# Perceiver block in raw Bass: cross-attention streamed over 98 context tiles, then quantised self-attention and binarised FFN, with hand-written semaphores on five engines

A Trainium2 kernel in raw Bass, reviewed for correctness before it was run.

## The reference

~~~python
import numpy as np
import jax
import jax.numpy as jnp
def _softmax(x, axis=-1):
    return jax.nn.softmax(x, axis=axis)
def _gelu(x):
    return jax.nn.gelu(x, approximate=True)
def _silu(x):
    return jax.nn.silu(x)
def _sigmoid(x):
    return jax.nn.sigmoid(x)
def _layernorm(x, axis=-1, eps=1e-05):
    m = jnp.mean(x, axis=axis, keepdims=True)
    v = jnp.var(x, axis=axis, keepdims=True)
    return (x - m) / jnp.sqrt(v + eps)
def _scatter_add(tgt, idx, src, axis=0):
    return tgt.at[idx].add(src)
def _segment_sum(src, seg, n):
    return jax.ops.segment_sum(src, seg, n)
kernel_name = 'mk_perceiver_d1_seqx_r4_af3934'
def setup_inputs(seed: int=0):
    np.random.seed(seed)
    _w = jnp.asarray
    def _rec_inputs():
        import jax
        import jax.numpy as jnp
        _rk = jax.random.key(seed)
        x = -0.0002928 + 1 * jax.random.normal(jax.random.fold_in(_rk, 1), (1, 128, 256), jnp.float32)
        _lenS = 128 - jax.random.randint(jax.random.fold_in(_rk, 7), (1,), 0, max(1, 128 // 4) + 1, jnp.int32)
        _lenS2 = 12544 - jax.random.randint(jax.random.fold_in(_rk, 8), (1,), 0, max(1, 12544 // 4) + 1, jnp.int32)
        _ctx_1024P = jax.random.normal(jax.random.fold_in(_rk, 11), (1, 16, 256), jnp.float32)
        _ctx_1024c = jax.random.dirichlet(jax.random.fold_in(_rk, 511), 0.3 * jnp.ones((16,), jnp.float32), (1, 12544))
        _ctx_1024t = jnp.einsum('bsk,bkd->bsd', _ctx_1024c, _ctx_1024P)
        _ctx_1024t = _ctx_1024t * jax.lax.rsqrt(jnp.mean(jnp.square(_ctx_1024t)) + 1e-12) * 0.953939
        ctx_1024 = -1.39393e-06 + 0.999914 * (_ctx_1024t + 0.3 * jax.random.normal(jax.random.fold_in(_rk, 611), (1, 12544, 256), jnp.float32))
        return (x, ctx_1024)
    x, ctx_1024 = _rec_inputs()
    def _L0_xattn_setup():
        import jax, jax.numpy as jnp
        import numpy as np
        D_MODEL = 256
        NUM_HEADS = 16
        HEAD_DIM = D_MODEL // NUM_HEADS
        SCALE = HEAD_DIM ** (-0.5)
        BIAS_LEN = 128
        ROPE_BASE = 10000.0
        LN_EPS = 1e-05
        def _layernorm(x, gamma, beta):
            mu = jnp.mean(x, axis=-1, keepdims=True)
            var = jnp.mean(jnp.square(x - mu), axis=-1, keepdims=True)
            return (x - mu) * jax.lax.rsqrt(var + LN_EPS) * gamma + beta
        def _rope(x, cos, sin):
            half = HEAD_DIM // 2
            c = cos[None, None, :, :]
            s = sin[None, None, :, :]
            x_even, x_odd = (x[..., :half], x[..., half:])
            return jnp.concatenate([x_even * c - x_odd * s, x_even * s + x_odd * c], axis=-1)
        def _temporal_bias(L_q, L_kv):
            pos = jnp.arange(BIAS_LEN, dtype=jnp.float32)
            dist = jnp.abs(pos[None, :] - pos[:, None])
            bias = jnp.exp(-dist * 0.1) - dist * 0.05
            if L_q <= BIAS_LEN and L_kv <= BIAS_LEN:
                return bias[:L_q, :L_kv]
            return jax.image.resize(bias, (L_q, L_kv), method='bilinear')
        key = jax.random.key(seed)
        ks = jax.random.split(key, 8)
        B, Lq, Lkv = (8, 128, 128)
        return {'decoder_hidden': jax.random.normal(ks[0], (B, Lq, D_MODEL), jnp.float32), 'encoder_output': jax.random.normal(ks[1], (B, Lkv, D_MODEL), jnp.float32), 'Wqkv': jax.random.normal(ks[2], (3 * D_MODEL, D_MODEL), jnp.float32) * 0.02, 'Wout': jax.random.normal(ks[3], (D_MODEL, D_MODEL), jnp.float32) * 0.02, 'b_out': jnp.zeros((D_MODEL,), jnp.float32), 'Wgate': jax.random.normal(ks[4], (D_MODEL, D_MODEL), jnp.float32) * 0.02, 'b_gate': jnp.zeros((D_MODEL,), jnp.float32), 'gamma': jnp.ones((D_MODEL,), jnp.float32), 'beta': jnp.zeros((D_MODEL,), jnp.float32)}
    _L0_xattn_all = _L0_xattn_setup()
    _L0_xattn_in = {k: v for k, v in _L0_xattn_all.items() if k in ('Wqkv', 'Wout', 'b_out', 'Wgate', 'b_gate', 'gamma', 'beta')}
    del _L0_xattn_all
    def _L0_attn_setup():
        import jax, jax.numpy as jnp
        import numpy as np
        EPS_RMS = 1e-06
        EPS_Q = 1e-05
        def rmsnorm(x, g):
            var = jnp.mean(x * x, axis=-1, keepdims=True)
            return g * (x * jax.lax.rsqrt(var + EPS_RMS))
        def activation_quant(x):
            scale = 127.0 / jnp.clip(jnp.max(jnp.abs(x), axis=-1, keepdims=True), EPS_Q)
            y = jnp.clip(jnp.round(x * scale), -128, 127) / scale
            return x + jax.lax.stop_gradient(y - x)
        def weight_quant(w):
            s = jnp.clip(jnp.mean(jnp.abs(w)), EPS_Q)
            y = jnp.clip(jnp.round(w / s), -1, 1) * s
            return w + jax.lax.stop_gradient(y - w)
        def bitlinear(x, w, g):
            xq = activation_quant(rmsnorm(x, g))
            wq = weight_quant(w)
            return jnp.einsum('btc,oc->bto', xq, wq)
        key = jax.random.key(seed)
        ks = jax.random.split(key, 5)
        B, T, C = (2, 512, 256)
        std = 1.0 / np.sqrt(C)
        inp = {'x': jax.random.normal(ks[0], (B, T, C), jnp.float32), 'wq': jax.random.normal(ks[1], (C, C), jnp.float32) * std, 'wk': jax.random.normal(ks[2], (C, C), jnp.float32) * std, 'wv': jax.random.normal(ks[3], (C, C), jnp.float32) * std, 'wo': jax.random.normal(ks[4], (C, C), jnp.float32) * std, 'gq': jnp.ones((C,), jnp.float32), 'gk': jnp.ones((C,), jnp.float32), 'gv': jnp.ones((C,), jnp.float32), 'go': jnp.ones((C,), jnp.float32)}
        return inp
    _L0_attn_all = _L0_attn_setup()
    _L0_attn_in = {k: v for k, v in _L0_attn_all.items() if k in ('wq', 'wk', 'wv', 'wo', 'gq', 'gk', 'gv', 'go')}
    del _L0_attn_all
    def _L0_ffn_setup():
        import jax, jax.numpy as jnp
        import numpy as np
        def _binarize(w):
            alpha = jax.lax.stop_gradient(jnp.mean(jnp.abs(w), axis=1, keepdims=True))
            bw = alpha * jnp.sign(w)
            return w + jax.lax.stop_gradient(bw - w)
        key = jax.random.key(seed)
        k1, k2, k3, k4, k5 = jax.random.split(key, 5)
        D, H = (256, 1024)
        x = jax.random.normal(k1, (64, 196, D), dtype=jnp.float32)
        w1 = jax.random.normal(k2, (H, D), dtype=jnp.float32) * 0.02
        b1 = jax.random.normal(k3, (H,), dtype=jnp.float32) * 0.02
        w2 = jax.random.normal(k4, (D, H), dtype=jnp.float32) * 0.02
        b2 = jax.random.normal(k5, (D,), dtype=jnp.float32) * 0.02
        return {'x': x, 'w1': w1, 'b1': b1, 'w2': w2, 'b2': b2}
    _L0_ffn_all = _L0_ffn_setup()
    _L0_ffn_in = {k: v for k, v in _L0_ffn_all.items() if k in ('w1', 'b1', 'w2', 'b2')}
    del _L0_ffn_all
    return {'x': x, 'ctx_1024': ctx_1024, 'L0_xattn_Wqkv': _L0_xattn_in['Wqkv'], 'L0_xattn_Wout': _L0_xattn_in['Wout'], 'L0_xattn_b_out': _L0_xattn_in['b_out'], 'L0_xattn_Wgate': _L0_xattn_in['Wgate'], 'L0_xattn_b_gate': _L0_xattn_in['b_gate'], 'L0_xattn_gamma': _L0_xattn_in['gamma'], 'L0_xattn_beta': _L0_xattn_in['beta'], 'L0_attn_wq': _L0_attn_in['wq'], 'L0_attn_wk': _L0_attn_in['wk'], 'L0_attn_wv': _L0_attn_in['wv'], 'L0_attn_wo': _L0_attn_in['wo'], 'L0_attn_gq': _L0_attn_in['gq'], 'L0_attn_gk': _L0_attn_in['gk'], 'L0_attn_gv': _L0_attn_in['gv'], 'L0_attn_go': _L0_attn_in['go'], 'L0_ffn_w1': _L0_ffn_in['w1'], 'L0_ffn_b1': _L0_ffn_in['b1'], 'L0_ffn_w2': _L0_ffn_in['w2'], 'L0_ffn_b2': _L0_ffn_in['b2']}
def reference(x, ctx_1024, L0_xattn_Wqkv, L0_xattn_Wout, L0_xattn_b_out, L0_xattn_Wgate, L0_xattn_b_gate, L0_xattn_gamma, L0_xattn_beta, L0_attn_wq, L0_attn_wk, L0_attn_wv, L0_attn_wo, L0_attn_gq, L0_attn_gk, L0_attn_gv, L0_attn_go, L0_ffn_w1, L0_ffn_b1, L0_ffn_w2, L0_ffn_b2):
    import jax
    import jax.numpy as jnp
    def _L0_xattn_ref(decoder_hidden, encoder_output, Wqkv, Wout, b_out, Wgate, b_gate, gamma, beta):
        import jax, jax.numpy as jnp
        import numpy as np
        D_MODEL = 256
        NUM_HEADS = 16
        HEAD_DIM = D_MODEL // NUM_HEADS
        SCALE = HEAD_DIM ** (-0.5)
        BIAS_LEN = 128
        ROPE_BASE = 10000.0
        LN_EPS = 1e-05
        def _layernorm(x, gamma, beta):
            mu = jnp.mean(x, axis=-1, keepdims=True)
            var = jnp.mean(jnp.square(x - mu), axis=-1, keepdims=True)
            return (x - mu) * jax.lax.rsqrt(var + LN_EPS) * gamma + beta
        def _rope(x, cos, sin):
            half = HEAD_DIM // 2
            c = cos[None, None, :, :]
            s = sin[None, None, :, :]
            x_even, x_odd = (x[..., :half], x[..., half:])
            return jnp.concatenate([x_even * c - x_odd * s, x_even * s + x_odd * c], axis=-1)
        def _temporal_bias(L_q, L_kv):
            pos = jnp.arange(BIAS_LEN, dtype=jnp.float32)
            dist = jnp.abs(pos[None, :] - pos[:, None])
            bias = jnp.exp(-dist * 0.1) - dist * 0.05
            if L_q <= BIAS_LEN and L_kv <= BIAS_LEN:
                return bias[:L_q, :L_kv]
            return jax.image.resize(bias, (L_q, L_kv), method='bilinear')
        B, L_q, _ = decoder_hidden.shape
        L_kv = encoder_output.shape[1]
        residual = decoder_hidden
        q_in = _layernorm(decoder_hidden, gamma, beta)
        kv_in = _layernorm(encoder_output, gamma, beta)
        q = q_in @ Wqkv[:D_MODEL].T
        k = kv_in @ Wqkv[D_MODEL:2 * D_MODEL].T
        v = kv_in @ Wqkv[2 * D_MODEL:].T
        q = q.reshape(B, L_q, NUM_HEADS, HEAD_DIM).transpose(0, 2, 1, 3)
        k = k.reshape(B, L_kv, NUM_HEADS, HEAD_DIM).transpose(0, 2, 1, 3)
        v = v.reshape(B, L_kv, NUM_HEADS, HEAD_DIM).transpose(0, 2, 1, 3)
        L = max(L_q, L_kv)
        inv_freq = 1.0 / ROPE_BASE ** (jnp.arange(0, HEAD_DIM, 2, dtype=jnp.float32) / HEAD_DIM)
        freqs = jnp.arange(L, dtype=jnp.float32)[:, None] * inv_freq[None, :]
        cos, sin = (jnp.cos(freqs), jnp.sin(freqs))
        q = _rope(q, cos[:L_q], sin[:L_q])
        k = _rope(k, cos[:L_kv], sin[:L_kv])
        scores = jnp.einsum('bhqd,bhkd->bhqk', q, k) * SCALE
        scores = scores + _temporal_bias(L_q, L_kv)[None, None, :, :]
        attn = jax.nn.softmax(scores, axis=-1)
        attended = jnp.einsum('bhqk,bhkd->bhqd', attn, v)
        attended = attended.transpose(0, 2, 1, 3).reshape(B, L_q, D_MODEL)
        attended = attended @ Wout.T + b_out
        gate = jax.nn.sigmoid(attended @ Wgate.T + b_gate)
        output = gate * attended + (1.0 - gate) * residual
        return output
    def _L0_attn_ref(x, wq, wk, wv, wo, gq, gk, gv, go):
        import jax, jax.numpy as jnp
        import numpy as np
        EPS_RMS = 1e-06
        EPS_Q = 1e-05
        def rmsnorm(x, g):
            var = jnp.mean(x * x, axis=-1, keepdims=True)
            return g * (x * jax.lax.rsqrt(var + EPS_RMS))
        def activation_quant(x):
            scale = 127.0 / jnp.clip(jnp.max(jnp.abs(x), axis=-1, keepdims=True), EPS_Q)
            y = jnp.clip(jnp.round(x * scale), -128, 127) / scale
            return x + jax.lax.stop_gradient(y - x)
        def weight_quant(w):
            s = jnp.clip(jnp.mean(jnp.abs(w)), EPS_Q)
            y = jnp.clip(jnp.round(w / s), -1, 1) * s
            return w + jax.lax.stop_gradient(y - w)
        def bitlinear(x, w, g):
            xq = activation_quant(rmsnorm(x, g))
            wq = weight_quant(w)
            return jnp.einsum('btc,oc->bto', xq, wq)
        B, T, C = x.shape
        n_head = 16
        head_dim = C // n_head
        q = bitlinear(x, wq, gq).reshape(B, T, n_head, head_dim).transpose(0, 2, 1, 3)
        k = bitlinear(x, wk, gk).reshape(B, T, n_head, head_dim).transpose(0, 2, 1, 3)
        v = bitlinear(x, wv, gv).reshape(B, T, n_head, head_dim).transpose(0, 2, 1, 3)
        att = jnp.einsum('bhqd,bhkd->bhqk', q, k) * (1.0 / np.sqrt(head_dim))
        causal = jnp.tril(jnp.ones((T, T), dtype=bool))
        att = jnp.where(causal[None, None], att, -jnp.inf)
        att = jax.nn.softmax(att, axis=-1)
        y = jnp.einsum('bhqk,bhkd->bhqd', att, v)
        y = y.transpose(0, 2, 1, 3).reshape(B, T, C)
        return bitlinear(y, wo, go)
    def _L0_ffn_ref(x, w1, b1, w2, b2):
        import jax, jax.numpy as jnp
        import numpy as np
        def _binarize(w):
            alpha = jax.lax.stop_gradient(jnp.mean(jnp.abs(w), axis=1, keepdims=True))
            bw = alpha * jnp.sign(w)
            return w + jax.lax.stop_gradient(bw - w)
        bw1 = _binarize(w1)
        h = jnp.einsum('bsd,hd->bsh', x, bw1) + b1
        h = jax.nn.gelu(h, approximate=False)
        bw2 = _binarize(w2)
        out = jnp.einsum('bsh,dh->bsd', h, bw2) + b2
        return out
    x = x + _L0_xattn_ref(_layernorm(x, axis=-1), ctx_1024, L0_xattn_Wqkv, L0_xattn_Wout, L0_xattn_b_out, L0_xattn_Wgate, L0_xattn_b_gate, L0_xattn_gamma, L0_xattn_beta)
    x = x + _L0_attn_ref(_layernorm(x, axis=-1), L0_attn_wq, L0_attn_wk, L0_attn_wv, L0_attn_wo, L0_attn_gq, L0_attn_gk, L0_attn_gv, L0_attn_go)
    x = x + _L0_ffn_ref(_layernorm(x, axis=-1), L0_ffn_w1, L0_ffn_b1, L0_ffn_w2, L0_ffn_b2)
    return x
_drawn_inputs = setup_inputs
def setup_inputs(seed=0):
    import zlib
    import numpy as np
    out = dict(_drawn_inputs(seed))
    spreads = {'L0_xattn_b_out': (0.0, 0.1),
     'L0_xattn_b_gate': (0.0, 0.385),
     'L0_xattn_gamma': (1.0, 0.6),
     'L0_xattn_beta': (0.0, 0.63),
     'L0_attn_gq': (1.0, 0.2),
     'L0_attn_gk': (1.0, 0.2),
     'L0_attn_gv': (1.0, 0.2),
     'L0_attn_go': (1.0, 0.2)}
    factors = {'L0_xattn_Wgate': 6.38, 'L0_ffn_b1': 8.0, 'L0_ffn_b2': 4.792}
    for name, (base, spread) in spreads.items():
        noise = np.random.default_rng([zlib.crc32(name.encode()), seed]).standard_normal(out[name].shape)
        drawn = base * np.exp(spread * noise) if base else spread * noise
        out[name] = jnp.asarray(drawn.astype(out[name].dtype))
    for name, factor in factors.items():
        out[name] = (out[name] * factor).astype(out[name].dtype)
    return out
~~~

## The kernel

A first version; none has passed the check yet.

The kernel streams 12544 context tokens in tiles of 128 through LayerNorm, K/V projection, RoPE, scores and exp. Numerators and denominators accumulate in one PSUM bank, under a precomputed upper bound on the scores instead of a running maximum. Split fp16 products keep near-fp32 accuracy, and the temporal bias rides in 12 extra contraction rows. The gate, BitNet attention and binarised FFN then run serially in the SBUF space that the context tiles leave behind.

~~~python
from contextlib import ExitStack
import numpy as np
import concourse.bass as bass
from concourse import mybir
F32 = mybir.dt.float32
F16 = mybir.dt.float16
BF16 = mybir.dt.bfloat16
ALU = mybir.AluOpType
ACT = mybir.ActivationFunctionType
AX_X = mybir.AxisListType.X
RMAX = bass.bass_isa.ReduceOp.max
P = 128
D = 256
C = D // P
H = 16
HD = D // H
PAIRS = H // 2
T = 12544 // P
SRC = 4
KROWS = 96 + 3 * SRC
VW = 32
HID = 1024
HC = HID // P
RING = 4
X_SCALE = 16.0
W_SCALE = 32.0
S_SCALE = 16.0
LN_EPS = 1e-5
RMS_EPS = 1e-6
ROUND = 12582912.0
NEG = -1e30
class Steps:
    def __init__(self, sem, names):
        self.sem, self.names, self.n = sem, names.split(), 0
    def mark(self, ins, name):
        assert self.names[self.n] == name, (self.names[self.n], name)
        self.n += 1
        ins.then_inc(self.sem, 1)
    def wait(self, eng, name):
        eng.wait_ge(self.sem, self.names.index(name) + 1)
DVE_STEPS = """ones vt0 vt idb betab wg kvhi kvlo x_st x_mv x_va res x2_st x2_mv x2_va xq xqT crow ck qb qc qs qr
    qhi qhi2 qlo qhat qhats qsq qn wsq wf csq cf kbnd bnd bmax nbias
    osb rden att attc attT ae aeT z e1 gate dd dg x1 l1_st l1_mv l1_va h
    wab wabs ws ws2 wr wt0 wt1 wtern ab1 ab2 alpha1 alpha2
    rva hn rn mx mxc rsc sc cod0 cod1 cod codT tw q3 qkT0 qbd0 qkT1 qbd1 vv0 vv
    sm smx smd pT osb2 rden2 y yva yn yrn ymx ymxc yrsc ysc ycod0 ycod1 ycod ycodT ytw yo x2
    l2_st l2_mv l2_va l2 l2T oa ob out"""
ACT_STEPS = "ez sg1 sg2 hsq ex ysq ge"
PE_STEPS = """crow xqT q qT bnd oT attT ae aeT z wsum alpha1 alpha2
    codT q3 qkT0 qkT1 sc pT o2 oT2 ycodT yo l2T hid out"""
POOL_STEPS = "mhalf x_rs x2_rs roots bmax l1_rs h_rs y_rs l2_rs"
FIRST, LOOP0, LOOP1, LAST = -6, 4, 92, T + 1
def halves_swapped(ap):
    return ap.rearrange("p (h u e) -> p h u e", u=2, e=8)[:, :, ::-1, :]
def by_pair(ap):
    return ap.rearrange("p (a n) -> p a n", a=PAIRS)
def over_heads(ap):
    return ap.to_broadcast([P, H, HD])
def perceiver_block(nc, A, out):
    with ExitStack() as ctx:
        def sb(name, shape, dt=F32):
            return ctx.enter_context(nc.sbuf_tensor(name, shape, dt))
        def ps(name, shape, dt=F32):
            return ctx.enter_context(nc.psum_tensor(name, shape, dt))
        def sem(name):
            return ctx.enter_context(nc.semaphore(name))
        ctx_sb = sb("ctx_sb", [P, T, D])
        rope = sb("rope", [P, T, 2 * HD])
        mstat = sb("mstat", [P, RING, 6])
        mv = sb("mv", [P, RING, 2])
        va = sb("va", [P, RING, 1])
        rs = sb("rs", [P, RING, 1])
        xn = sb("xn", [P, 2, D])
        xsplit = sb("xsplit", [P, 2, 2, D], F16)
        xT = sb("xT", [P, 2, 4, P], F16)
        kb = sb("kb", [P, 2, D])
        kc = sb("kc", [P, 2, D])
        ks = sb("ks", [P, 2, D])
        kr = sb("kr", [P, 2, D])
        kp = sb("kp", [P, 2, PAIRS, 3, 2 * HD], F16)
        khat = sb("khat", [P, RING, PAIRS * P], F16)
        vt = sb("vt", [P, RING, H, VW])
        qhat = sb("qhat", [P, RING, H * P], F16)
        pr = sb("pr", [P, 2, 2, 8 * P])
        wgs = sb("wgs", [P, C, 3 * D])
        kvh = sb("kvh", [P, C, 2 * D], F16)
        kvl = sb("kvl", [P, C, 2 * D], F16)
        cols = sb("cols", [P, 2 * C + HC])
        rows = sb("rows", [P, 7, D])
        idf = sb("idf", [P, P])
        idh = sb("idh", [P, P], F16)
        idb = sb("idb", [P, P], BF16)
        masks = sb("masks", [P, 2 + 8 + P])
        hmask = masks[:, 0:2]
        hmask8 = masks[:, 2:10]
        causal = masks[:, 10:10 + P]
        mhalf = sb("mhalf", [P, 1])
        half = sb("half", [P, 48])
        ones = sb("ones", [P, P])
        crow = sb("crow", [P, 3 * D])
        ck = sb("ck", [P, D])
        xs = sb("xs", [P, D])
        res = sb("res", [P, D])
        st = sb("st", [P, 6])
        smv = sb("smv", [P, 2])
        sva = sb("sva", [P, 1])
        srs = sb("srs", [P, 1])
        tT = sb("tT", [P, C, P])
        qr = sb("qr", [P, D])
        norms = sb("norms", [P, 3 * H])
        roots = sb("roots", [P, 3 * H])
        kbnd = sb("kbnd", [P, H])
        bnd = sb("bnd", [P, H])
        bmx = sb("bmx", [P, 2])
        nbias = sb("nbias", [P, 1])
        rden = sb("rden", [P, H])
        junk = sb("junk", [P, D])
        sqs = sb("sqs", [P, 1])
        mx3 = sb("mx3", [P, 3])
        mc3 = sb("mc3", [P, 3])
        ri3 = sb("ri3", [P, 3])
        sc3 = sb("sc3", [P, 3])
        tw = sb("tw", [P, 3])
        smx = sb("smx", [P, H])
        wabs = sb("wabs", [P, 4])
        wsc = sb("wsc", [P, 4])
        wsr = sb("wsr", [P, 4])
        alpha1 = sb("alpha1", [P, HC])
        flat = ctx_sb[:, :, :].rearrange("p t c -> p (t c)")
        used = [0]
        def late(n):
            used[0] += n
            assert used[0] <= T * D
            return flat[:, used[0] - n:used[0]]
        wog = late(4 * D).rearrange("p (w c n) -> p w c n", w=2, c=C)
        wat = late(8 * D).rearrange("p (w c n) -> p w c n", w=4, c=C)
        w1 = late(C * HID).rearrange("p (c n) -> p c n", c=C)
        w2 = late(HC * D).rearrange("p (c n) -> p c n", c=HC)
        LATE_TILES = used[0] // D
        watt = late(4 * D).bitcast(BF16).rearrange("p (w c n) -> p w c n", w=4, c=C)
        big = late(H * P)
        big2 = late(H * P)
        qbd = late(2 * 8 * P).rearrange("p (c h q) -> p c h q", c=C, h=8)
        qkT = late(4 * P).rearrange("p (c a q) -> p c a q", c=C, a=2)
        hidT = late(HC * P).rearrange("p (c q) -> p c q", c=HC)
        rn = late(3 * D).rearrange("p (w n) -> p w n", w=3)
        codes = late(3 * D).rearrange("p (w n) -> p w n", w=3)
        codeb = late(3 * P).bitcast(BF16).rearrange("p (w n) -> p w n", w=3)
        codeT = late(3 * P).bitcast(BF16).rearrange("p (w c q) -> p w c q", w=3, c=C)
        q3 = late(3 * D).rearrange("p (w n) -> p w n", w=3)
        vv = late(H * VW).rearrange("p (h n) -> p h n", h=H)
        osb = late(4 * P)
        att, ae, ez, ae_z, x1, hb, alpha2 = [late(D) for _ in range(7)]
        ab1 = big.rearrange("p (c n) -> p c n", c=C)
        ab2 = big2.rearrange("p (c n) -> p c n", c=HC)
        EARLY_TILE = 72
        used[0] = EARLY_TILE * D
        wqkv = late(3 * C * D).rearrange("p (c n) -> p c n", c=C)
        betab = late(C * P).rearrange("p (c n) -> p c n", c=C)
        sq = late(C * D).rearrange("p (c n) -> p c n", c=C)
        xq, qb, qc, qs = [late(D) for _ in range(4)]
        qp = late(3 * P).bitcast(F16).rearrange("p (a w n) -> p a w n", a=PAIRS, w=3)
        psS = [ps(f"psS{i}", [P, 8 * P]) for i in range(2)]
        psO = ps("psO", [P, 4 * P])
        psKV = ps("psKV", [P, 2 * D])
        psKT = ps("psKT", [P, 512])
        psXT = ps("psXT", [P, 512])
        ktv = psKT[:, :].bitcast(F16)
        xtv = psXT[:, :].bitcast(F16)
        ctx_in, w_in, rows_in, late_in, rope_in = [sem(n) for n in ("ctx_in", "w_in", "rows_in", "late_in", "rope_in")]
        tab_in = [sem(f"tab_in{k}") for k in range(RING)]
        stats_s, mv_s, va_s, rs_s = [sem(n) for n in ("stats_s", "mv_s", "va_s", "rs_s")]
        xn_s, xhi_s, xlo_s, xt_ps, xt_sb = [sem(n) for n in ("xn_s", "xhi_s", "xlo_s", "xt_ps", "xt_sb")]
        kv_ps, kb_s, v_s, kc_s, ks_s, kr_s = [sem(n) for n in ("kv_ps", "kb_s", "v_s", "kc_s", "ks_s", "kr_s")]
        khi_s, klo_s, kt_ps, kt_sb = [sem(n) for n in ("khi_s", "klo_s", "kt_ps", "kt_sb")]
        sc_ps = [sem(f"sc_ps{i}") for i in range(2)]
        ex_s = [sem(f"ex_s{i}") for i in range(2)]
        pv_s = [sem(f"pv_s{i}") for i in range(2)]
        out_s = sem("out_s")
        x1_s = sem("x1_s")
        tw_s = sem("tw_s")
        dve = Steps(sem("dve_s"), DVE_STEPS)
        act = Steps(sem("act_s"), ACT_STEPS)
        pe = Steps(sem("pe_s"), PE_STEPS)
        pool = Steps(sem("pool_s"), POOL_STEPS)
        def tile_of(t):
            return slice(t, t + 1) if isinstance(t, int) else bass.ts(t, 1)
        def slots(eng, slot):
            for t in range(FIRST, LOOP0):
                slot(t, t % RING, lambda o, t=t: (t + o) // RING)
            with eng.Fori(LOOP0 // RING, LOOP1 // RING) as i:
                for k in range(RING):
                    slot(i * RING + k, k, lambda o, k=k: i + (k + o) // RING)
            for t in range(LOOP1, LAST):
                slot(t, t % RING, lambda o, t=t: (t + o) // RING)
        def live(t):
            return not isinstance(t, int) or 0 <= t < T
        def after(eng, s, t):
            if not isinstance(t, int) or t >= 0:
                eng.wait_ge(s, t + 1)
        block = ctx.enter_context(nc.Block())
        @block.sync
        def _(sp):
            cv = A["ctx"].rearrange("(t p) c -> p t c", p=P)
            sp.dma_start(ctx_sb[:, 0:RING, :], cv[:, 0:RING, :]).then_inc(ctx_in, 16)
            sp.dma_start(rope[:], A["rope"]).then_inc(rope_in, 16)
            def tables(t, k):
                after(sp, sc_ps[1], t - RING)
                ti = tile_of(t)
                sp.dma_start(khat[96:KROWS, k, :], A["hatk"][ti].rearrange("o r n -> r (o n)")).then_inc(tab_in[k], 16)
                sp.dma_start(qhat[96:KROWS, k, :], A["biasq"][ti].rearrange("o r n -> r (o n)")).then_inc(tab_in[k], 16)
            for t in range(RING):
                tables(t, t)
            AHEAD = 5
            FULL, EARLY = T // RING, EARLY_TILE // RING
            def tokens(i):
                sp.wait_ge(ctx_in, i * 16)
                sp.dma_start(ctx_sb[:, bass.ts(i, RING), :], cv[:, bass.ts(i, RING), :]).then_inc(ctx_in, 16)
            def group_tables(i):
                for k in range(RING):
                    tables(i * RING + k, k)
            with sp.Fori(1, AHEAD + 1) as i:
                tokens(i)
            with sp.Fori(1, EARLY - AHEAD) as i:
                tokens(i + AHEAD)
                group_tables(i)
            dve.wait(sp, "nbias")
            with sp.Fori(EARLY - AHEAD, FULL - AHEAD) as i:
                tokens(i + AHEAD)
                group_tables(i)
            sp.wait_ge(ctx_in, 16 * FULL)
            sp.dma_start(ctx_sb[:, FULL * RING:T, :], cv[:, FULL * RING:T, :]).then_inc(ctx_in, 16)
            with sp.Fori(FULL - AHEAD, FULL) as i:
                group_tables(i)
            for t in range(FULL * RING, T):
                tables(t, t % RING)
            sp.wait_ge(xn_s, LATE_TILES)
            sp.dma_start(wog, A["wog"]).then_inc(late_in, 16)
            sp.dma_start(wat, A["wat"]).then_inc(late_in, 16)
            sp.dma_start(w1, A["w1T"].rearrange("(c p) n -> p c n", p=P)).then_inc(late_in, 16)
            sp.dma_start(w2, A["w2T"].rearrange("(c p) n -> p c n", p=P)).then_inc(late_in, 16)
            dve.wait(sp, "out")
            sp.dma_start(out[0], xs[:]).then_inc(out_s, 16)
            sp.wait_ge(out_s, 16)
        @block.gpsimd
        def _(g):
            g.memset(half[:], 0.5)
            pool.mark(g.memset(mhalf[:], -0.5), "mhalf")
            pool.wait(g, "mhalf")
            def rsqrt(name, step):
                dve.wait(g, step)
                pool.mark(g.tensor_tensor(srs[:], sva[:], mhalf[:], ALU.pow), name)
            rsqrt("x_rs", "x_va")
            rsqrt("x2_rs", "x2_va")
            dve.wait(g, "cf")
            pool.mark(g.tensor_tensor(roots[:], norms[:], half[:], ALU.pow), "roots")
            dve.wait(g, "bmax")
            pool.mark(g.partition_all_reduce(bmx[:, 1:2], bmx[:, 0:1], P, RMAX), "bmax")
            def slot(t, k, group):
                if live(t + 6):
                    r = (k + 6) % RING
                    after(g, va_s, t + 6)
                    after(g, xn_s, t + 6 - RING)
                    g.tensor_tensor(rs[:, r, :], va[:, r, :], mhalf[:], ALU.pow).then_inc(rs_s, 1)
                if live(t + 2):
                    b = k % 2
                    after(g, kb_s, t + 2)
                    after(g, kr_s, t)
                    if t == -2 if isinstance(t, int) else False:
                        g.wait_ge(rope_in, 16)
                    g.tensor_tensor(ks[:, b, :].rearrange("p (h u e) -> p h u e", u=2, e=8), halves_swapped(kb[:, b, :]),
                                    over_heads(rope[:, tile_of(t + 2), HD:2 * HD]).rearrange("p h (u e) -> p h u e", u=2),
                                    ALU.mult).then_inc(ks_s, 1)
            slots(g, slot)
            rsqrt("l1_rs", "l1_va")
            rsqrt("h_rs", "rva")
            rsqrt("y_rs", "yva")
            rsqrt("l2_rs", "l2_va")
        @block.scalar
        def _(a):
            a.dma_start(xs[:], A["x"][0]).then_inc(w_in, 16)
            a.dma_start(wqkv, A["wqkvT"].rearrange("(c p) n -> p c n", p=P)).then_inc(w_in, 16)
            a.dma_start(cols[:], A["cols"]).then_inc(w_in, 16)
            a.dma_start(idf[:], A["idf"]).then_inc(w_in, 16)
            a.dma_start(idh[:], A["idh"]).then_inc(w_in, 16)
            a.dma_start(masks[:], A["masks"]).then_inc(w_in, 16)
            a.dma_start(rows[:].rearrange("p w n -> p (w n)"), A["rows"].partition_broadcast(P)).then_inc(rows_in, 16)
            def slot(t, k, group):
                if live(t + 1):
                    b = (k + 1) % 2
                    after(a, kr_s, t + 1)
                    after(a, kt_ps, t - 1)
                    a.activation(kp[:, b, :, 0::2, :], by_pair(kr[:, b, :]).unsqueeze(2).to_broadcast([P, PAIRS, 2, 2 * HD]),
                                 ACT.Copy).then_inc(khi_s, 1)
                if live(t):
                    exps(t, k, 0)
                if live(t + 3):
                    b = (k + 3) % 2
                    after(a, xt_ps, t + 3)
                    after(a, kv_ps, t + 1)
                    a.activation(xT[:, b, :, :].rearrange("p j q -> p (j q)"), xtv[:, 0:4 * P], ACT.Copy).then_inc(xt_sb, 1)
                if live(t + 2):
                    r = (k + 2) % RING
                    after(a, kb_s, t + 2)
                    after(a, pv_s[1], t - 2)
                    if t == -2 if isinstance(t, int) else False:
                        dve.wait(a, "vt")
                    a.activation(vt[:, r, :, 0:HD], psKV[:, D:2 * D].rearrange("p (h e) -> p h e", h=H), ACT.Copy,
                                 scale=1.0 / (X_SCALE * W_SCALE)).then_inc(v_s, 1)
                if live(t):
                    exps(t, k, 1)
            def exps(t, k, s):
                if t == 0 if isinstance(t, int) else False:
                    dve.wait(a, "nbias")
                after(a, sc_ps[s], t)
                after(a, pv_s[s], t - 2)
                a.activation(pr[:, k % 2, s, :], psS[s][:, :], ACT.Exp, bias=nbias[:],
                             scale=1.0 / (S_SCALE * S_SCALE)).then_inc(ex_s[s], 1)
            slots(a, slot)
            dve.wait(a, "z")
            act.mark(a.activation(ez, ae_z, ACT.Exp, scale=-1.0), "ez")
            dve.wait(a, "alpha2")
            pe.wait(a, "alpha2")
            act.mark(a.activation(w1, w1, ACT.Sign), "sg1")
            act.mark(a.activation(w2, w2, ACT.Sign), "sg2")
            dve.wait(a, "h")
            act.mark(a.activation(junk[:], hb, ACT.Square, accum_out=sqs[:]), "hsq")
            dve.wait(a, "smd")
            act.mark(a.activation(big2, big, ACT.Exp, scale=HD ** -0.5), "ex")
            dve.wait(a, "y")
            act.mark(a.activation(junk[:], att, ACT.Square, accum_out=sqs[:]), "ysq")
            for c in range(HC):
                if c == 0:
                    pe.wait(a, "hid")
                ins = a.activation(hidT[:, c, :], psS[0][:, c * P:(c + 1) * P], ACT.Gelu,
                                   bias=cols[:, 2 * C + c:2 * C + c + 1], scale=alpha1[:, c:c + 1])
            act.mark(ins, "ge")
        @block.tensor
        def _(te):
            def mm(o, l, r, start, stop, **kw):
                return te.matmul(o, l, r, start=start, stop=stop, **kw)
            def turn(name, dst, src, ident):
                for c in range(C):
                    ins = te.transpose(dst[:, c * P:(c + 1) * P], src[:, c * P:(c + 1) * P], ident)
                pe.mark(ins, name)
            te.wait_ge(w_in, 16 * 6)
            dve.wait(te, "betab")
            for n0, n1 in ((0, 512), (512, 768)):
                for c in range(C):
                    ins = mm(psS[0][:, n0:n1], betab[:, c, :], wqkv[:, c, n0:n1], c == 0, c == C - 1)
            pe.mark(ins, "crow")
            dve.wait(te, "xq")
            turn("xqT", psXT, xq, idf[:])
            dve.wait(te, "xqT")
            for c in range(C):
                ins = mm(psKV[:, 0:D], tT[:, c, :], wgs[:, c, 0:D], c == 0, c == C - 1)
            pe.mark(ins, "q")
            dve.wait(te, "qlo")
            for p in range(PAIRS):
                ins = te.transpose(ktv[0:96, p * P:(p + 1) * P], qp[:, p].rearrange("p w n -> p (w n)"), idh[:])
            pe.mark(ins, "qT")
            dve.wait(te, "wsq")
            for c in range(C):
                ins = mm(psS[1][:, 0:D], ones[:], sq[:, c, :], c == 0, c == C - 1)
            pe.mark(ins, "bnd")
            def scores(t, k, s, group):
                after(te, kt_sb, t)
                te.wait_ge(tab_in[k], 32 * group(0) + 32)
                after(te, ex_s[s], t - 1)
                if t == 0 if isinstance(t, int) else False:
                    dve.wait(te, "qhats")
                    dve.wait(te, "wf")
                for p in range(4 * s, 4 * s + 4):
                    ins = mm(psS[s][:, (p % 4) * 2 * P:(p % 4 + 1) * 2 * P], khat[0:KROWS, k, p * P:(p + 1) * P],
                             qhat[0:KROWS, k, p * 2 * P:(p + 1) * 2 * P], True, True)
                ins.then_inc(sc_ps[s], 1)
            def values(t, k, s):
                after(te, v_s, t)
                after(te, ex_s[s], t)
                for g in range(2):
                    for j in range(4):
                        h = 8 * s + 4 * g + j
                        first = isinstance(t, int) and t == 0 and s == 0 and g == 0
                        ins = mm(psO[32 * j:32 * j + VW, (2 * s + g) * P:(2 * s + g + 1) * P], vt[:, k, h, :],
                                 pr[:, k % 2, s, (h % 8) * P:(h % 8 + 1) * P], first,
                                 isinstance(t, int) and t == T - 1, skip_group_check=True)
                ins.then_inc(pv_s[s], 1)
            def slot(t, k, group):
                if live(t):
                    scores(t, k, 0, group)
                if live(t - 1):
                    values(t - 1, (k - 1) % RING, 1)
                if live(t + 2):
                    b = k % 2
                    after(te, xt_sb, t + 2)
                    after(te, v_s, t + 1)
                    if t == -2 if isinstance(t, int) else False:
                        dve.wait(te, "qb")
                    prods = [(0, kvh), (0, kvl), (1, kvh), (1, kvl), (2, kvh), (3, kvh)]
                    for n, (j, w) in enumerate(prods):
                        ins = mm(psKV[:, :], xT[:, b, j, :], w[:, j % 2, :], n == 0, n == 5)
                    ins.then_inc(kv_ps, 1)
                if live(t + 1):
                    b = (k + 1) % 2
                    after(te, khi_s, t + 1)
                    after(te, klo_s, t + 1)
                    after(te, kt_sb, t)
                    for p in range(PAIRS):
                        ins = te.transpose(ktv[0:96, p * P:(p + 1) * P], kp[:, b, p].rearrange("p w n -> p (w n)"), idh[:])
                    ins.then_inc(kt_ps, 1)
                if live(t):
                    scores(t, k, 1, group)
                    values(t, k, 0)
                if live(t + 4):
                    b = k % 2
                    after(te, xlo_s, t + 4)
                    after(te, xt_sb, t + 3)
                    for j in range(4):
                        ins = te.transpose(xtv[:, j * P:(j + 1) * P], xsplit[:, b, j // 2, (j % 2) * P:(j % 2 + 1) * P], idh[:])
                    ins.then_inc(xt_ps, 1)
            slots(te, slot)
            def product(name, o, lT, w, l_ready):
                dve.wait(te, l_ready)
                for c in range(C):
                    ins = mm(o, lT[:, c, :], w[:, c, :], c == 0, c == C - 1)
                pe.mark(ins, name)
            def heads_back(name, src_ready):
                dve.wait(te, src_ready)
                for g in range(4):
                    ins = te.transpose(psS[0][:, g * P:(g + 1) * P], osb[:, g * P:(g + 1) * P], idf[:])
                pe.mark(ins, name)
            heads_back("oT", "osb")
            te.wait_ge(late_in, 64)
            dve.wait(te, "attc")
            turn("attT", psXT, att, idf[:])
            product("ae", psKV[:, 0:D], tT, wog[:, 0], "attT")
            dve.wait(te, "ae")
            turn("aeT", psXT, ae, idf[:])
            product("z", psKV[:, 0:D], tT, wog[:, 1], "aeT")
            dve.wait(te, "wabs")
            pe.mark(mm(psKT[:, 0:4], ones[:], wabs[:], True, True), "wsum")
            dve.wait(te, "ab1")
            for n in range(HC):
                for c in range(C):
                    ins = mm(psS[1][:, n:n + 1], ab1[:, c, n * P:(n + 1) * P], ones[:, 0:1], c == 0, c == C - 1)
            pe.mark(ins, "alpha1")
            dve.wait(te, "ab2")
            for n in range(HC):
                ins = mm(psKV[:, D:2 * D], ones[:], ab2[:, n, :], n == 0, n == HC - 1)
            pe.mark(ins, "alpha2")
            dve.wait(te, "cod")
            xtb = psXT[:, :].bitcast(BF16)
            for w in range(3):
                for c in range(C):
                    ins = te.transpose(xtb[:, (2 * w + c) * P:(2 * w + c + 1) * P], codeb[:, w, c * P:(c + 1) * P], idb[:])
            pe.mark(ins, "codT")
            dve.wait(te, "codT")
            for w in range(3):
                for c in range(C):
                    ins = mm(psS[0][:, w * D:(w + 1) * D], codeT[:, w, c, :], watt[:, w, c, :], c == 0, c == C - 1)
            pe.mark(ins, "q3")
            dve.wait(te, "q3")
            for c in range(C):
                if c:
                    dve.wait(te, "qbd0")
                for w in range(2):
                    ins = te.transpose(psXT[:, w * P:(w + 1) * P], q3[:, w, c * P:(c + 1) * P], idf[:])
                pe.mark(ins, f"qkT{c}")
            dve.wait(te, "qbd1")
            for h in range(H):
                ins = mm(psS[h // 8][:, (h % 8) * P:(h % 8 + 1) * P], qbd[:, h // 8, h % 8, :], qkT[:, h // 8, 1, :], True, True)
            pe.mark(ins, "sc")
            act.wait(te, "ex")
            for h in range(H):
                ins = te.transpose(psS[h // 8][:, (h % 8) * P:(h % 8 + 1) * P], big2[:, h * P:(h + 1) * P], idf[:])
            pe.mark(ins, "pT")
            dve.wait(te, "pT")
            for g in range(4):
                for j in range(4):
                    h = 4 * g + j
                    ins = mm(psO[32 * j:32 * j + VW, g * P:(g + 1) * P], vv[:, h, :], big[:, h * P:(h + 1) * P], g == 0, True,
                             skip_group_check=True)
            pe.mark(ins, "o2")
            heads_back("oT2", "osb2")
            dve.wait(te, "ycod")
            for c in range(C):
                ins = te.transpose(xtb[:, c * P:(c + 1) * P], codeb[:, 0, c * P:(c + 1) * P], idb[:])
            pe.mark(ins, "ycodT")
            dve.wait(te, "ycodT")
            for c in range(C):
                ins = mm(psKV[:, 0:D], codeT[:, 0, c, :], watt[:, 3, c, :], c == 0, c == C - 1)
            pe.mark(ins, "yo")
            dve.wait(te, "l2")
            turn("l2T", psXT, hb, idf[:])
            dve.wait(te, "l2T")
            act.wait(te, "sg2")
            for n in range(HC):
                for c in range(C):
                    ins = mm(psS[0][:, n * P:(n + 1) * P], w1[:, c, n * P:(n + 1) * P], tT[:, c, :], c == 0, c == C - 1)
            pe.mark(ins, "hid")
            act.wait(te, "ge")
            for n in range(HC):
                ins = mm(psKV[:, 0:D], hidT[:, n, :], w2[:, n, :], n == 0, n == HC - 1)
            pe.mark(ins, "out")
        @block.vector
        def _(v):
            def do(name, ins):
                dve.mark(ins, name)
                dve.wait(v, name)
            def tt(o, x, y, op):
                return v.tensor_tensor(o, x, y, op)
            def ts(o, x, s1, s2, op0, op1=ALU.bypass):
                if s2 is None:
                    return v.tensor_scalar(o, x, s1, None, op0)
                return v.tensor_scalar(o, x, s1, s2, op0, op1)
            def magnitude(o, x):
                return v.scalar_tensor_tensor(out=o, in0=x, scalar=-1.0, in1=x, op0=ALU.mult, op1=ALU.max)
            def norm(tag, src):
                do(tag + "_st", v.bn_stats(st[:], src))
                do(tag + "_mv", v.bn_aggr(smv[:], st[:]))
                do(tag + "_va", ts(sva[:], smv[:, 1:2], LN_EPS, None, ALU.add))
            def centred(name, dst, src, root):
                pool.wait(v, root)
                do(name, ts(dst, src, smv[:, 0:1], srs[:], ALU.subtract, ALU.mult))
            do("ones", v.memset(ones[:], 1.0))
            do("vt0", v.memset(vt[:].rearrange("p r h n -> p (r h n)"), 0.0))
            v.wait_ge(w_in, 16 * 6)
            do("vt", v.tensor_copy(vt[:, :, :, HD:HD + 1].rearrange("p r h n -> p r (h n)"),
                                   ones[:, 0:RING * H].rearrange("p (r h) -> p r h", r=RING)))
            do("idb", v.tensor_copy(idb[:], idf[:]))
            for c in range(C):
                ins = ts(betab[:, c, :], ones[:], cols[:, C + c:C + c + 1], None, ALU.mult)
            do("betab", ins)
            for c in range(C):
                ins = ts(wgs[:, c, :], wqkv[:, c, :], cols[:, c:c + 1], W_SCALE, ALU.mult, ALU.mult)
            do("wg", ins)
            do("kvhi", v.tensor_copy(kvh[:], wgs[:, :, D:3 * D]))
            do("kvlo", tt(kvl[:], wgs[:, :, D:3 * D], kvh[:], ALU.subtract))
            norm("x", xs[:])
            centred("res", res[:], xs[:], "x_rs")
            norm("x2", res[:])
            centred("xq", xq, res[:], "x2_rs")
            pe.wait(v, "xqT")
            do("xqT", v.tensor_copy(tT[:].rearrange("p c q -> p (c q)"), psXT[:, 0:D]))
            pe.wait(v, "crow")
            do("crow", v.tensor_copy(crow[:], psS[0][:, 0:3 * D]))
            do("ck", ts(ck[:], crow[:, D:2 * D], S_SCALE, None, ALU.mult))
            pe.wait(v, "q")
            do("qb", v.scalar_tensor_tensor(out=qb, in0=psKV[:, 0:D], scalar=1.0 / W_SCALE, in1=crow[:, 0:D], op0=ALU.mult, op1=ALU.add))
            v.wait_ge(rope_in, 16)
            do("qc", tt(qc.rearrange("p (h e) -> p h e", h=H), qb.rearrange("p (h e) -> p h e", h=H),
                        over_heads(rope[:, 0:1, 0:HD]), ALU.mult))
            do("qs", tt(qs.rearrange("p (h u e) -> p h u e", u=2, e=8), halves_swapped(qb),
                        over_heads(rope[:, 0:1, HD:2 * HD]).rearrange("p h (u e) -> p h u e", u=2), ALU.mult))
            do("qr", tt(qr[:], qc, qs, ALU.add))
            QS = S_SCALE * HD ** -0.5
            do("qhi", ts(qp[:, :, 0, :], by_pair(qr[:]), QS, None, ALU.mult))
            do("qhi2", v.tensor_copy(qp[:, :, 1, :], qp[:, :, 0, :]))
            do("qlo", v.scalar_tensor_tensor(out=qp[:, :, 2, :], in0=by_pair(qr[:]), scalar=QS, in1=qp[:, :, 0, :], op0=ALU.mult, op1=ALU.subtract))
            pe.wait(v, "qT")
            do("qhat", tt(qhat[0:96, 0, :].rearrange("p (a u q) -> p a u q", u=2, q=P),
                          ktv[0:96, :].rearrange("p (a u q) -> p a u q", u=1, q=P).to_broadcast([96, PAIRS, 2, P]),
                          hmask[0:96, :].rearrange("p (a u q) -> p a u q", a=1, q=1).to_broadcast([96, PAIRS, 2, P]), ALU.mult))
            do("qhats", v.tensor_copy(qhat[0:96, 1:RING, :], qhat[0:96, 0:1, :].to_broadcast([96, RING - 1, H * P])))
            do("qsq", tt(junk[:], qr[:], qr[:], ALU.mult))
            do("qn", v.tensor_reduce(norms[:, 0:H], junk[:].rearrange("p (h e) -> p h e", h=H), AX_X, ALU.add))
            do("wsq", tt(sq, wgs[:, :, D:2 * D], wgs[:, :, D:2 * D], ALU.mult))
            pe.wait(v, "bnd")
            do("wf", v.tensor_reduce(norms[:, H:2 * H], psS[1][:, 0:D].rearrange("p (h e) -> p h e", h=H), AX_X, ALU.add))
            do("csq", tt(junk[:], crow[:, D:2 * D], crow[:, D:2 * D], ALU.mult))
            do("cf", v.tensor_reduce(norms[:, 2 * H:3 * H], junk[:].rearrange("p (h e) -> p h e", h=H), AX_X, ALU.add))
            pool.wait(v, "roots")
            do("kbnd", v.scalar_tensor_tensor(out=kbnd[:], in0=roots[:, H:2 * H], scalar=D ** 0.5 / W_SCALE, in1=roots[:, 2 * H:3 * H],
                                              op0=ALU.mult, op1=ALU.add))
            do("bnd", tt(bnd[:], kbnd[:], roots[:, 0:H], ALU.mult))
            do("bmax", v.tensor_reduce(bmx[:, 0:1], bnd[:], AX_X, ALU.max))
            pool.wait(v, "bmax")
            do("nbias", ts(nbias[:], bmx[:, 1:2], -HD ** -0.5, -1.0, ALU.mult, ALU.add))
            def slot(t, k, group):
                n5, n6 = (k + 5) % 2, (k + 6) % RING
                if live(t + 6):
                    v.wait_ge(ctx_in, 16 * group(6) + 16)
                    v.bn_stats(mstat[:, n6, :], ctx_sb[:, tile_of(t + 6), :].rearrange("p o c -> p (o c)")).then_inc(stats_s, 1)
                if live(t + 5):
                    after(v, rs_s, t + 5)
                    v.tensor_scalar(xn[:, n5, :], ctx_sb[:, tile_of(t + 5), :].rearrange("p o c -> p (o c)"),
                                    mv[:, (k + 5) % RING, 0:1], rs[:, (k + 5) % RING, :], ALU.subtract, ALU.mult).then_inc(xn_s, 1)
                if live(t + 6):
                    after(v, stats_s, t + 6)
                if live(t + 1):
                    b = (k + 1) % 2
                    after(v, khi_s, t + 1)
                    v.tensor_tensor(kp[:, b, :, 1, :], by_pair(kr[:, b, :]), kp[:, b, :, 0, :], ALU.subtract).then_inc(klo_s, 1)
                if live(t + 6):
                    v.bn_aggr(mv[:, n6, :], mstat[:, n6, :]).then_inc(mv_s, 1)
                    after(v, mv_s, t + 6)
                    v.tensor_scalar(va[:, n6, :], mv[:, n6, 1:2], 1 / X_SCALE ** 2, LN_EPS / X_SCALE ** 2,
                                    ALU.mult, ALU.add).then_inc(va_s, 1)
                if live(t + 5):
                    after(v, xn_s, t + 5)
                    after(v, xt_ps, t + 3)
                    v.tensor_copy(xsplit[:, n5, 0, :], xn[:, n5, :]).then_inc(xhi_s, 1)
                    after(v, xhi_s, t + 5)
                    v.tensor_tensor(xsplit[:, n5, 1, :], xn[:, n5, :], xsplit[:, n5, 0, :], ALU.subtract).then_inc(xlo_s, 1)
                if live(t + 2):
                    b = k % 2
                    after(v, kv_ps, t + 2)
                    after(v, ks_s, t)
                    v.scalar_tensor_tensor(out=kb[:, b, :], in0=psKV[:, 0:D], scalar=S_SCALE / (X_SCALE * W_SCALE),
                                           in1=ck[:], op0=ALU.mult, op1=ALU.add).then_inc(kb_s, 1)
                if live(t + 1):
                    r = (k + 1) % RING
                    after(v, kt_ps, t + 1)
                    after(v, sc_ps[1], t + 1 - RING)
                    v.tensor_copy(khat[0:96, r, :], ktv[0:96, :]).then_inc(kt_sb, 1)
                if live(t + 2):
                    b = k % 2
                    after(v, kb_s, t + 2)
                    v.tensor_tensor(kc[:, b, :].rearrange("p (h e) -> p h e", h=H), kb[:, b, :].rearrange("p (h e) -> p h e", h=H),
                                    over_heads(rope[:, tile_of(t + 2), 0:HD]), ALU.mult).then_inc(kc_s, 1)
                    after(v, kc_s, t + 2)
                    after(v, ks_s, t + 2)
                    after(v, khi_s, t)
                    v.tensor_tensor(kr[:, b, :], kc[:, b, :], ks[:, b, :], ALU.add).then_inc(kr_s, 1)
            slots(v, slot)
            def weighted(tag_r, tag_a, dst):
                o4 = psS[0][:, 0:4 * P].rearrange("p (h n) -> p h n", h=H)
                do(tag_r, v.reciprocal(rden[:], o4[:, :, HD]))
                do(tag_a, tt(dst.rearrange("p (h e) -> p h e", h=H), o4[:, :, 0:HD],
                             rden[:].unsqueeze(2).to_broadcast([P, H, HD]), ALU.mult))
            after(v, pv_s[1], T - 1)
            do("osb", v.tensor_copy(osb, psO[:, :]))
            pe.wait(v, "oT")
            weighted("rden", "att", att)
            do("attc", tt(att, att, crow[:, 2 * D:3 * D], ALU.add))
            pe.wait(v, "attT")
            do("attT", v.tensor_copy(tT[:].rearrange("p c q -> p (c q)"), psXT[:, 0:D]))
            v.wait_ge(rows_in, 16)
            pe.wait(v, "ae")
            do("ae", tt(ae, psKV[:, 0:D], rows[:, 0, :], ALU.add))
            pe.wait(v, "aeT")
            do("aeT", v.tensor_copy(tT[:].rearrange("p c q -> p (c q)"), psXT[:, 0:D]))
            pe.wait(v, "z")
            do("z", tt(ae_z, psKV[:, 0:D], rows[:, 1, :], ALU.add))
            act.wait(v, "ez")
            do("e1", ts(ez, ez, 1.0, None, ALU.add))
            do("gate", v.reciprocal(ez, ez))
            do("dd", tt(ae, ae, res[:], ALU.subtract))
            do("dg", tt(ae, ae, ez, ALU.mult))
            v.tensor_tensor(x1, xs[:], res[:], ALU.add).then_inc(x1_s, 1)
            v.wait_ge(x1_s, 1)
            do("x1", tt(x1, x1, ae, ALU.add))
            norm("l1", x1)
            centred("h", hb, x1, "l1_rs")
            do("wab", magnitude(big, wat.rearrange("p w c n -> p (w c n)")))
            do("wabs", v.tensor_reduce(wabs[:], big.rearrange("p (w n) -> p w n", w=4), AX_X, ALU.add))
            pe.wait(v, "wsum")
            do("ws", ts(wsc[:], psKT[:, 0:4], 1.0 / (D * D), 1e-5, ALU.mult, ALU.max))
            do("ws2", v.reciprocal(wsr[:], wsc[:]))
            do("wr", tt(big.rearrange("p (w n) -> p w n", w=4), wat.rearrange("p w c n -> p w (c n)"),
                        wsr[:].unsqueeze(2).to_broadcast([P, 4, 2 * D]), ALU.mult))
            do("wt0", ts(big, big, 1.0, -1.0, ALU.min, ALU.max))
            do("wt1", ts(big, big, ROUND, None, ALU.add))
            do("wtern", ts(watt.rearrange("p w c n -> p (w c n)"), big, -ROUND, None, ALU.add))
            do("ab1", magnitude(ab1.rearrange("p c n -> p (c n)"), w1.rearrange("p c n -> p (c n)")))
            do("ab2", magnitude(ab2.rearrange("p c n -> p (c n)"), w2.rearrange("p c n -> p (c n)")))
            pe.wait(v, "alpha1")
            do("alpha1", ts(alpha1[:], psS[1][:, 0:HC], 1.0 / D, None, ALU.mult))
            pe.wait(v, "alpha2")
            do("alpha2", ts(alpha2, psKV[:, D:2 * D], 1.0 / HID, None, ALU.mult))
            def quantised(tag, n, gains, rms_ready):
                act.wait(v, rms_ready)
                do({"": "rva", "y": "yva"}[tag], ts(sva[:], sqs[:], 1.0 / D, RMS_EPS, ALU.mult, ALU.add))
                pool.wait(v, {"": "h_rs", "y": "y_rs"}[tag])
                src = hb if tag == "" else att
                do(tag + ("hn" if tag == "" else "n"), ts(junk[:], src[:], srs[:], None, ALU.mult))
                r = rn[:, 0:n, :]
                do(tag + "rn", tt(r, junk[:].unsqueeze(1).to_broadcast([P, n, D]), gains, ALU.mult))
                do(tag + "mx", v.tensor_reduce(mx3[:, 0:n], r, AX_X, ALU.max, apply_absolute_value=True))
                do(tag + "mxc", ts(mc3[:, 0:n], mx3[:, 0:n], 1e-5, None, ALU.max))
                do(tag + "rsc", v.reciprocal(ri3[:, 0:n], mc3[:, 0:n]))
                do(tag + "sc", ts(sc3[:, 0:n], ri3[:, 0:n], 127.0, None, ALU.mult))
                cd = codes[:, 0:n, :]
                do(tag + "cod0", tt(cd, r, sc3[:, 0:n].unsqueeze(2).to_broadcast([P, n, D]), ALU.mult))
                do(tag + "cod1", ts(cd, cd, ROUND, None, ALU.add))
                do(tag + "cod", ts(codeb[:, 0:n, :], cd, -ROUND, None, ALU.add))
                pe.wait(v, tag + "codT")
                do(tag + "codT", v.tensor_copy(codeT[:, 0:n].rearrange("p w c q -> p (w c q)"), psXT[:, :].bitcast(BF16)[:, 0:n * D]))
            quantised("", 3, rows[:, 3:6, :], "hsq")
            v.tensor_tensor(tw[:], mc3[:], wsc[:, 0:3], ALU.mult).then_inc(tw_s, 1)
            v.wait_ge(tw_s, 1)
            do("tw", ts(tw[:], tw[:], 1.0 / 127, None, ALU.mult))
            pe.wait(v, "q3")
            do("q3", tt(q3, psS[0][:, 0:3 * D].rearrange("p (w n) -> p w n", w=3), tw[:].unsqueeze(2).to_broadcast([P, 3, D]), ALU.mult))
            for c in range(C):
                pe.wait(v, f"qkT{c}")
                do(f"qkT{c}", v.tensor_copy(qkT[:, c].rearrange("p a q -> p (a q)"), psXT[:, 0:2 * P]))
                do(f"qbd{c}", tt(qbd[:, c], qkT[:, c, 0:1, :].to_broadcast([P, 8, P]), hmask8.unsqueeze(2).to_broadcast([P, 8, P]), ALU.mult))
            do("vv0", v.tensor_copy(vv, vt[:, 0]))
            do("vv", v.tensor_copy(vv[:, :, 0:HD], q3[:, 2, :].rearrange("p (h e) -> p h e", h=H)))
            pe.wait(v, "sc")
            bh = big.rearrange("p (h q) -> p h q", h=H)
            for s in range(2):
                ins = tt(bh[:, 8 * s:8 * s + 8, :], psS[s][:, :].rearrange("p (h q) -> p h q", h=8),
                         causal.unsqueeze(1).to_broadcast([P, 8, P]), ALU.add)
            do("sm", ins)
            do("smx", v.tensor_reduce(smx[:], bh, AX_X, ALU.max))
            do("smd", tt(bh, bh, smx[:].unsqueeze(2).to_broadcast([P, H, P]), ALU.subtract))
            pe.wait(v, "pT")
            for s in range(2):
                ins = v.tensor_copy(big[:, s * 8 * P:(s + 1) * 8 * P], psS[s][:, :])
            do("pT", ins)
            pe.wait(v, "o2")
            do("osb2", v.tensor_copy(osb, psO[:, :]))
            pe.wait(v, "oT2")
            weighted("rden2", "y", att)
            quantised("y", 1, rows[:, 6:7, :], "ysq")
            v.tensor_tensor(tw[:, 0:1], mc3[:, 0:1], wsc[:, 3:4], ALU.mult).then_inc(tw_s, 1)
            v.wait_ge(tw_s, 2)
            do("ytw", ts(tw[:, 0:1], tw[:, 0:1], 1.0 / 127, None, ALU.mult))
            pe.wait(v, "yo")
            do("yo", ts(junk[:], psKV[:, 0:D], tw[:, 0:1], None, ALU.mult))
            do("x2", tt(x1, x1, junk[:], ALU.add))
            norm("l2", x1)
            centred("l2", hb, x1, "l2_rs")
            pe.wait(v, "l2T")
            do("l2T", v.tensor_copy(tT[:].rearrange("p c q -> p (c q)"), psXT[:, 0:D]))
            pe.wait(v, "out")
            do("oa", tt(junk[:], psKV[:, 0:D], alpha2, ALU.mult))
            do("ob", tt(junk[:], junk[:], rows[:, 2, :], ALU.add))
            do("out", tt(xs[:], junk[:], x1, ALU.add))
def bias_factors():
    f = np.float32
    pos = np.arange(P, dtype=f)
    dist = np.abs(pos[None, :] - pos[:, None])
    bias = (np.exp(-dist * f(0.1)) - dist * f(0.05)).astype(f)
    at = ((np.arange(T * P, dtype=f) + f(0.5)) * f(P / (T * P)) - f(0.5)).astype(f)
    w = np.maximum(f(0), f(1) - np.abs(at[None, :] - pos[:, None])).astype(f)
    w = (w / w.sum(0, keepdims=True)).astype(f)
    hatk = np.zeros((T, 3 * SRC, PAIRS, P), np.float16)
    biasq = np.zeros((T, 3 * SRC, H, P), np.float16)
    for t in range(T):
        s0 = int(min(max(np.floor(at[t * P]), 0), P - SRC))
        k = w[s0:s0 + SRC, t * P:(t + 1) * P] * f(S_SCALE)
        q = bias[:, s0:s0 + SRC].T * f(S_SCALE)
        assert np.count_nonzero(w[:, t * P:(t + 1) * P]) == np.count_nonzero(k)
        kh, qh = k.astype(np.float16), q.astype(np.float16)
        kl, ql = (k - kh).astype(np.float16), (q - qh).astype(np.float16)
        for n, (a, b) in enumerate(((kh, qh), (kl, qh), (kh, ql))):
            hatk[t, n * SRC:(n + 1) * SRC] = a[:, None, :]
            biasq[t, n * SRC:(n + 1) * SRC] = b[:, None, :]
    return hatk.reshape(T, 3 * SRC, PAIRS * P), biasq.reshape(T, 3 * SRC, H * P)
def rope_table():
    f = np.float32
    inv = (f(1.0) / np.power(f(10000.0), np.arange(0, HD, 2, dtype=f) / f(HD))).astype(f)
    ang = (np.arange(T * P, dtype=f)[:, None] * inv[None, :]).astype(f)
    c, s = np.cos(ang).astype(f), np.sin(ang).astype(f)
    tab = np.concatenate([c, c, -s, s], axis=1)
    return np.ascontiguousarray(tab.reshape(T, P, 2 * HD).transpose(1, 0, 2))
def kernel(**inputs):
    import concourse.bacc as bacc
    from concourse.bass_utils import run_bass_kernel_spmd
    I = {n: np.asarray(v) for n, v in inputs.items()}
    x3 = lambda n: I["L0_" + n]
    chunks = lambda w: w.T.reshape(C, P, D).transpose(1, 0, 2)
    masks = np.zeros((P, 10 + P), np.float32)
    r = np.arange(P)
    masks[:, 0:2] = (r[:, None] % 32) // HD == np.arange(2)[None, :]
    masks[:, 2:10] = r[:, None] // HD == np.arange(8)[None, :]
    masks[:, 10:] = np.where(r[None, :] <= r[:, None], 0.0, NEG)
    hatk, biasq = bias_factors()
    arrays = {
        "x": I["x"],
        "ctx": I["ctx_1024"][0],
        "wqkvT": x3("xattn_Wqkv").T,
        "wog": np.stack([chunks(x3("xattn_Wout")), chunks(x3("xattn_Wgate"))], axis=1),
        "wat": np.stack([chunks(x3("attn_w" + n)) for n in "qkvo"], axis=1),
        "w1T": x3("ffn_w1").T,
        "w2T": x3("ffn_w2").T,
        "cols": np.concatenate([x3("xattn_gamma").reshape(C, P), x3("xattn_beta").reshape(C, P), x3("ffn_b1").reshape(HC, P)]).T,
        "rows": np.concatenate([x3("xattn_b_out"), x3("xattn_b_gate"), x3("ffn_b2")] + [x3("attn_g" + n) for n in "qkvo"]),
        "idf": np.eye(P, dtype=np.float32),
        "idh": np.eye(P, dtype=np.float16),
        "masks": masks,
        "rope": rope_table(),
        "hatk": hatk,
        "biasq": biasq,
    }
    arrays = {n: np.ascontiguousarray(v) for n, v in arrays.items()}
    nc = bacc.Bacc("TRN2", target_bir_lowering=False, num_devices=1)
    A = {n: nc.dram_tensor(f"in_{n}", v.shape, mybir.dt.from_np(v.dtype), kind="ExternalInput").ap() for n, v in arrays.items()}
    out = nc.dram_tensor("out", (1, P, D), F32, kind="ExternalOutput").ap()
    perceiver_block(nc, A, out)
    result = run_bass_kernel_spmd(nc, [{f"in_{n}": v for n, v in arrays.items()}], core_ids=[0])
    return result.results[0]["out"]
~~~

## The check

The check is the build for the chip, then a run in the instruction-level simulator with its race detector on. The run must end, and the outputs must be finite and agree with the reference within bounds. The ways it can end:

A. it passes
B. a data race: two accesses to the same memory (SBUF, PSUM or DRAM) that nothing orders, a PSUM bank conflict among them
C. a semaphore race: a wait that different increments can meet, or an increment or clear that is not ordered with a wait and can change what the wait sees
D. deadlock or hang: instructions wait on each other for ever, whether the build finds the cycle, the simulator stops, or the run times out
E. NaN or inf turns up in an output or on the way
F. wrong values: finite, but they differ from the reference by more than the check allows
G. a read of memory that was never written or still holds another tile's data, or an access out of bounds
H. the build refuses the kernel: no space, an operand or instruction that the hardware rules do not allow, or a check of the builder such as low-precision accumulation
I. the chip stops the program with an error

## The review, before the run

**Space.** The SBUF tensors sum to about 209.8 kB per partition, led by `ctx_sb` at 100352 B. The usable figure is about 208 KiB, so they fit with about 3 kB spare. PSUM uses 2+2+1+1+1+1 = 8 banks. `late` ends at 21760 of 25088 floats, and the early scratch covers tiles 72 to 86.5.

**Reuse of `ctx_sb`.** Tokens 18 and up overwrite `wqkv`, `qp` and `sq` only after `dve.wait(sp, "nbias")`. By then DVE has waited on `crow`, `xqT`, `qT` and `bnd`, so the PE reads are finished. The late weights wait for `xn_s >= 28`, and `LATE_TILES` is 28. Other late buffers are first written after DVE has read every tile, or by ACT behind a DVE step.

**Loop counts.** Slots cover -6..3, 4..91 (`Fori(1, 23)`) and 92..98, and each semaphore rises once per tile. The last wait is `pv_s[1]` for tile 97, produced in PE slot 98. Token groups 0..23 plus the tail give `ctx_in` = 400, matching `16 * group(6) + 16` at group 24. `tab_in[k]` rises by 32 per tile. Two DMAs share it, but only the full 32 is awaited.

**Deadlock.** Within slot t, `khi` needs only earlier slots. Then follow `klo`, `kv_ps`, `kb`, `ks`, `v_s`, `kt_ps`, `kt_sb` and `kr`, with no backward edge. While token groups remain to be issued, the SP queue runs at least four token groups ahead of what its table waits require.

**Ring hazards.**
- `xsplit` waits `xt_ps(t+3)`, and `xT` waits `kv_ps(t+1)`.
- `kb` waits `ks_s(t)`, `ks` waits `kr_s(t)`, and `kr` waits `khi_s(t)`.
- `kp` waits `kt_ps(t-1)`, `khat` waits `sc_ps[1](t-3)`, and `pr` and `vt` wait `pv_s(t-2)`.
- `xn` has no direct wait on its last reader. The wait on `rs_s` is downstream of a later DVE `va_s`, which closes it.
- Same-engine RAW pairs on DVE are fenced: `mv_s`, `xn_s`, `xhi_s`, `kb_s`, `kc_s`.

**PSUM banks.** ACT reads the V half of `psKV` only after `kb_s`, so DVE and ACT never share that bank, and PE waits `v_s`. `psS`, `psKT` and `psXT` each wait on their reader.

**Accumulation bits.** `first` is set for s=0, g=0 and all four j. As the Trainium skill's page "PSUM — Partial Sum Buffer" states, such a matmul clears the whole bank on its quadrant. The remaining column groups therefore overwrite first and add afterwards. `o2` repeats the pattern with `g == 0`.

**Uninitialised reads.** `vt` is zeroed, then column 16 is set to one. `khat` and `qhat` rows 0:96 come from DVE and 96:108 from DMA. The `ktv[0:96, :]` and `xtv[:, 0:512]` reads are fully written.

**Numerics.** K carries 16 and Q carries 16·0.25; the bias factors carry 16 each, and Exp divides by 256. The bound is near 110·0.25+1, about 29, so the smallest useful exponentials are roughly 1e-17, safe in fp32. The V beta term returns through `attc`. `ROUND` gives round-half-even, and bf16 holds codes up to 127 exactly. Reciprocal-multiply in place of division may flip a rare rounding by one step, which is small.

**Tail order.** Step lists match the code and names are unique. DVE reads `wat` without waiting `late_in`, but PE waited for it before `attT`, and DVE waited on `attT`. ACT runs the signs before `hsq`; DVE needs `hsq` only after `alpha2`, so there is no cycle.

**Least trusted place.** Builder acceptance deserves the least trust: the reversed slice in `halves_swapped`, `ALU.pow` on GpSimd, positional arguments to `partition_all_reduce` and `tensor_reduce`, and fp32 matmuls into 32-partition slices. The skill's page "TensorE: Matmul & The Clock Gate" allows output starts at 0, 32, 64 and 96. No rule shown forbids the others.

Chances: A 64, B 6, C 2, D 3, E 2, F 7, G 3, H 12, I 1.

Forecast: A

## The result

The version passed the check.

## Why

The version passed the check: a build, then a simulator run with the race detector on and the outputs compared. That is the only run shown. The accounts below come from the code, and none of the altered versions they mention was run.

**Hand-over from set-up to the stream.** `after` drops its wait for negative tile numbers, so tile 0 lacks the steady-state wait on each bank's last reader. Another line covers each case:
- `psKT` holds the transposed Q until DVE's `qhat`. For tile 0 PE waits on `klo_s`, which DVE raises only in its slots, after `qhat`.
- `psXT` is covered the same way by `xlo_s`, which comes after `xqT`.
- `psKV` has `dve.wait(te, "qb")`.
- `psS` has `dve.wait(te, "qhats")` and `dve.wait(te, "wf")`.

The `"qb"` wait is not the sole cover for `psKV`: the first K/V product also waits on `xt_sb`, which follows tile 0's `xlo_s`, and DVE raises that after `qb`. The first scores likewise wait on `kt_sb`, which DVE raises in its slots, after `wf`.

**`psKV` under three engines.** PE writes it and raises `kv_ps`. DVE reads the K half and raises `kb_s`. ACT reads the V half only after `kb_s`, and PE rewrites only after `v_s`. Had ACT waited on `kv_ps` instead, DVE and ACT would read one bank with nothing ordering them.

**One accumulator for 98 tiles.** `first` holds only for tile 0, `s == 0`, `g == 0`, once in each of the four quadrants. `values(0, 0)` runs in slot 0 and `values(0, 1)` in slot 1, so the clear precedes every other column group. Starting each group separately would clear its neighbours' written-bits and let a later product overwrite their sums. The page "PSUM — Partial Sum Buffer" describes that loss.

**Loop bounds.** `LOOP1` is 92, so the last dynamic slot is 91. Its furthest look-ahead is tile 97, which is `T - 1`. In the dynamic loop `live` is always true, so one more group of four would reach tile 101, outside `ctx_sb`. The first and last tiles stay in the static parts, where `t` is an integer and the special cases work.

**DMA counts.** `sp.wait_ge(ctx_in, i * 16)` leaves at most one token DMA in flight on `ctx_in`. Two DMAs share `tab_in[k]`, but PE awaits their whole 32. The next pair for that slot waits on `sc_ps[1]`, which PE raises after that wait. With several token DMAs in flight, a count could be met by a mix of their increments.

**Reused space.** Token groups 18 and up overwrite the set-up scratch only after `nbias`, when DVE has already waited for `crow`, `xqT`, `qT` and `bnd`. The late weights cover exactly 28 tiles and wait for `xn_s` to reach 28.

**Numerics.** The temporal bias is at most 1, and `nbias` subtracts the score bound plus 1, so the exponent is at most zero up to rounding. The high/low fp16 split keeps Q, K and the projections close to fp32. Codes up to 127 are exact in bf16.

The pass does not settle how much margin the comparison had, whether any quantised code differs from the reference by a step, or whether every wait is needed.

## On a chip

It also leaves open the speed on the chip; no chip run is shown.

## The review in hindsight

The forecast of A was right. Tracing the waits per buffer and the loop ranges decided it: slots -6..3, 4..91 and 92..98, `ctx_in` ending at 400, and no backward edge within a slot. The 12 in 100 given to a refused build was the largest doubt. It concerned operand forms that the review could not close by a line of code, and the build accepted them all.

One step was thinner than it reads. "`psS`, `psKT` and `psXT` each wait on their reader" rests on steady-state terms that act from tile 1 on. For tile 0 the terms `after(te, kt_sb, t)`, `after(te, xt_sb, t + 3)` and `after(te, ex_s[s], t - 1)` have negative arguments and vanish. The set-up readers of those banks are ordered by other lines: `klo_s`, `xlo_s`, and the `qhats` and `wf` waits. The conclusion stands, but the review did not trace that hand-over.

The accumulator argument also relies on `values(t, k, 0)` running before the `s = 1` half of tile 0. The review used that order without quoting it.

## What to carry to other kernels

In a pipelined loop whose wait helper skips negative trips, check the first use of each buffer apart from the steady state, and find the line that orders it after the set-up code's last reader. For one PSUM bank shared by several accumulation groups that are open at once, confirm that the clearing product comes first in each quadrant and that nothing clears the bank again before the last product is added to the sums. Where DMAs share a semaphore, check that only one batch is in flight and that the wait takes its full count.
